# A change to a kernel

A Trainium2 kernel in raw Bass. Each change is traced through the code before it is run; then its result is given, and at the end why.

## The inputs

The reference program's inputs, by name, type and shape:

~~~text
x: float32 [625, 768]
src: int32 [20625]
dst: int32 [20625]
L0_gnn_W: float32 [768, 768]
L0_gnn_b: float32 [768]
L0_ffn_norm1_w: float32 [768]
L0_ffn_norm3_w: float32 [768]
L0_ffn_gate_w: float32 [8, 768]
L0_ffn_w1: float32 [8, 1024, 768]
L0_ffn_b1: float32 [8, 1024]
L0_ffn_w2: float32 [8, 768, 1024]
L0_ffn_b2: float32 [8, 768]
L0_ffn_w3: float32 [8, 1024, 768]
L0_ffn_b3: float32 [8, 1024]
L0_ffn_fc1_w: float32 [2048, 768]
L0_ffn_fc1_b: float32 [2048]
L0_ffn_fc2_w: float32 [768, 2048]
L0_ffn_fc2_b: float32 [768]
L1_gnn_W_fc: float32 [64, 64]
L1_gnn_attn_l: float32 [12, 64]
L1_gnn_attn_r: float32 [12, 64]
L1_gnn_W_res: float32 [64, 64]
L1_ffn_norm_w: float32 [768]
L1_ffn_router_w: float32 [8, 768]
L1_ffn_gate_w: float32 [8, 1536, 768]
L1_ffn_up_w: float32 [8, 1536, 768]
L1_ffn_down_w: float32 [8, 768, 1536]
~~~

## The kernel

This version passes the check below. Parts that the changes do not touch are left out, as marked.

~~~python
import concourse.bass as bass
from concourse import mybir
from contextlib import ExitStack
F32 = mybir.dt.float32
F16 = mybir.dt.float16
BF16 = mybir.dt.bfloat16
I32 = mybir.dt.int32
ALU = mybir.AluOpType
ACT = mybir.ActivationFunctionType
AX = mybir.AxisListType
T, D, H = 625, 768, 12
HD = D // H
# ... lines 13 to 15 left out
P, NT = 125, 5
KC = D // 128
# ... lines 18 to 24 left out
RING = 4
WS = 64.0
NEG = -1e30
BANK = 512
# ... lines 29 to 36 stand in the diff
        self.wide = D * (3 if gated else 2)
        self.cols = self.wide + (2 if bias else 0)
        self.raw = [sem(f"{name}_unit_loaded{r}") for r in range(RING)]
        self.hi = sem(f"{name}_unit_high")
# ... lines 41 to 54 left out
def bass_gnn_moe_stack(nc, x, src, dst, gnn_w, vecs, gate0, gate1, units0, units_s, units1,
                       bias_out, w_heads, attn_lr, out):
    ctx = ExitStack()
    with ctx:
        def sb(name, shape, dt=F32):
            return ctx.enter_context(nc.sbuf_tensor(name, shape, dt))
        def sem(name):
            return ctx.enter_context(nc.semaphore(name))
# ... lines 63 to 69 left out
        big = sb("big", [128, 7500])
        ext = sb("ext", [128, 6500])
# ... lines 72 to 74 left out
        wh = sb("wh", [128, RING, 3 * D], F16)
        wl = sb("wl", [128, RING, 3 * D], F16)
        ident = sb("ident", [128, 128])
# ... lines 78 to 100 left out
        cols = sb("cols", [P, 12, NT])
        a12 = sb("a12", [P, 2, NT, H + 1])
        region = lambda t, a, n: t[:, a:a + n]
        xf = xfb[:, :, 0:D]
        ft = xfb[:, :, :].rearrange("p t (h e) -> p t h e", h=H)
        tD = region(big, 0, KC * T).rearrange("p (c n) -> p c n", c=KC)
# ... lines 107 to 113 stand in the diff
        xTl = region(big, 3840, 768).bitcast(F16).rearrange("p (c n) -> p c n", c=KC)
        sbuf = region(big, 4608, 512).rearrange("p (s n) -> p s n", s=2)
        tbuf = region(big, 5120, 512).rearrange("p (s n) -> p s n", s=2)
        hh = region(big, 5632, 256).bitcast(F16).rearrange("p (s n) -> p s n", s=2)
        hl = region(big, 5888, 256).bitcast(F16).rearrange("p (s n) -> p s n", s=2)
# ... lines 119 to 124 stand in the diff
        relu2 = wh[0:P, :, :].rearrange("p a n -> p (a n)").bitcast(F32)[:, 0:NT * T]\
            .rearrange("p (s n) -> p s n", s=NT)
        wl32 = wl[:, :, :].rearrange("p a n -> p (a n)").bitcast(F32)
        junk = wl32[0:P, 0:T]
        wheads = wl32[:, 640:896]
        alr = ext[0:P, 0:2 * D].rearrange("p (a n) -> p a n", a=2)
        prod = ext[0:P, 1536:1536 + 2 * D].rearrange("p (a n) -> p a n", a=2)
        rows = ext[0:P, 0:6 * D].rearrange("p (s k n) -> p s k n", s=2, k=3)
        raw = [raw01[:, 0, :], raw01[:, 1, :], region(ext, 0, 3 * D + 2), region(ext, 2400, 3 * D + 2)]
        iota16 = sb("iota16", [P, T], F16)
        ps = ctx.enter_context(nc.psum_tensor("ps", [128, 8 * BANK], F32))
        def bank(b, n=1):
# ... lines 137 to 142 stand in the diff
        s_edge = sem("s_edge")
        s_wg = sem("s_wg")
        s_vec = [sem(f"s_vec{i}") for i in range(2)]
        s_small = sem("s_small")
        s_zero = sem("s_zero")
# ... lines 148 to 157 left out
        s_rowsok = sem("s_rowsok")
        s_tp = sem("s_tp")
        s_tpe = sem("s_tpe")
        s_hmm = sem("s_hmm")
# ... lines 162 to 176 stand in the diff
        s_lg = sem("s_lg")
        s_lge = sem("s_lge")
        s_lx = sem("s_lx")
# ... lines 180 to 206 left out
        s_tpa = sem("s_tpa")
# ... lines 208 to 226 left out
        def ffn_sync(sp, ph, n_pass, routed):
# ... lines 228 to 232 left out
            def load(i, e, u):
# ... lines 234 to 238 left out
                sp.dma_start(raw[u % RING][:, 0:ph.cols], unit).then_inc(ph.raw[u % RING], 16)
# ... lines 240 to 246 left out
        def ffn_pool(pool, ph, n_pass):
# ... lines 248 to 253 left out
            with pool.Fori(0, n_pass) as i:
# ... lines 255 to 261 left out
                pool.sem_inc(ph.yfree, 1)
        def ffn_scalar(act, ph, n_pass):
            half = ph.n // 2
            def high(i, u):
                g = i * ph.ic + u
                act.wait_ge(ph.raw[u % RING], i * (16 * ph.ic // RING) + 16 * (u // RING) + 16)
                act.wait_ge(ph.down, g + 1)
                if ph.bias:
                    nc.scalar.activation(bsm[:, u % RING, 0:1], raw[u % RING][:, ph.wide:ph.wide + 1], ACT.Copy)
                nc.scalar.activation(wh[:, u % RING, 0:ph.wide], raw[u % RING][:, 0:ph.wide], ACT.Copy,
                                     scale=WS).then_inc(ph.hi, 1)
            def x_high(i):
                for k in range(3):
                    act.wait_ge(ph.xt, i * 3 + k + 1)
                    src_ = bank(6 + k % 2).rearrange("p (c n) -> p c n", c=2)[:, :, 0:ph.n]
                    nc.scalar.activation(xTh[:, 2 * k:2 * k + 2, 0:ph.n], src_, ACT.Copy).then_inc(ph.xhi, 1)
# ... lines 278 to 280 left out
            with act.Fori(0, n_pass) as i:
                for u in range(ph.ic):
# ... lines 283 to 291 left out
                    nc.scalar.activation(sbuf[:, u % 2, 0:ph.n], a, ACT.Silu, bias=bias,
                                         scale=1.0 / WS).then_inc(ph.silu, 1)
# ... lines 294 to 296 left out
                nc.scalar.activation(yrows[0:half, 0, :], ps[0:half, 0:D], ACT.Copy,
                                     scale=1.0 / WS).then_inc(ph.ya, 1)
        def ffn_vector(dve, ph, n_pass):
            half = ph.n // 2
            def low(i, u):
                g = i * ph.ic + u
                dve.wait_ge(ph.hi, g + 1 + RING)
                if ph.bias and ph.gated:
                    nc.vector.tensor_scalar(bsm[:, u % RING, 1:2], raw[u % RING][:, ph.wide + 1:ph.wide + 2],
                                            WS, None, ALU.mult)
                nc.vector.scalar_tensor_tensor(
                    out=wl[:, u % RING, 0:ph.wide], in0=raw[u % RING][:, 0:ph.wide], scalar=WS,
                    in1=wh[:, u % RING, 0:ph.wide], op0=ALU.mult, op1=ALU.subtract).then_inc(ph.lo, 1)
            def x_low(i):
                for k in range(3):
                    dve.wait_ge(ph.xhi, i * 3 + k + 1)
                    src_ = bank(6 + k % 2).rearrange("p (c n) -> p c n", c=2)[:, :, 0:ph.n]
                    nc.vector.tensor_tensor(xTl[:, 2 * k:2 * k + 2, 0:ph.n], src_,
                                            xTh[:, 2 * k:2 * k + 2, 0:ph.n], ALU.subtract).then_inc(ph.xlo, 1)
# ... lines 316 to 318 left out
            with dve.Fori(0, n_pass) as i:
                for u in range(ph.ic):
# ... lines 321 to 323 left out
                    s_ = sbuf[:, u % 2, 0:ph.n]
                    h_, l_ = hh[:, u % 2, 0:ph.n], hl[:, u % 2, 0:ph.n]
                    if ph.gated:
                        gate = bank(4 + u % 2)[:, 256:256 + ph.n]
                        t_ = tbuf[:, u % 2, 0:ph.n]
                        if ph.bias:
                            dve.wait_ge(ph.lo, g + 1 + RING)
                            nc.vector.scalar_tensor_tensor(out=t_, in0=gate, scalar=bsm[:, u % RING, 1:2],
                                                           in1=s_, op0=ALU.add, op1=ALU.mult).then_inc(ph.hseq, 1)
                        else:
                            nc.vector.tensor_tensor(t_, gate, s_, ALU.mult).then_inc(ph.hseq, 1)
                        dve.wait_ge(ph.hseq, g * 2 + 1)
                        nc.vector.tensor_scalar(h_, t_, 1.0 / WS, None, ALU.mult).then_inc(ph.hseq, 1)
                        dve.wait_ge(ph.hseq, g * 2 + 2)
                        nc.vector.scalar_tensor_tensor(out=l_, in0=t_, scalar=1.0 / WS, in1=h_, op0=ALU.mult,
                                                       op1=ALU.subtract).then_inc(ph.h, 1)
                    else:
                        nc.vector.tensor_copy(h_, s_).then_inc(ph.hseq, 1)
                        dve.wait_ge(ph.hseq, g + 1)
                        nc.vector.tensor_tensor(l_, s_, h_, ALU.subtract).then_inc(ph.h, 1)
# ... lines 344 to 346 left out
                nc.vector.tensor_scalar(yrows[0:half, 1, :], ps[0:half, 2 * BANK:2 * BANK + D], 1.0 / WS, None,
                                        ALU.mult).then_inc(ph.yv, 1)
        def ffn_tensor(pe, ph, n_pass):
# ... lines 350 to 356 left out
            def rows_transposed(k, wait):
                if wait is not None:
# ... lines 359 to 407 left out
        def head_cols(rows_, j, q, width=HD):
            c = j * (2 * width) + width * q
            return rows_[:, c:c + width] if isinstance(c, int) else rows_[:, bass.ds(c, width)]
        def lagged(op, j, m, lag, first):
            if m >= lag:
                op(j, m - lag)
            elif not first:
                op(j - 1, m - lag + 10)
        @block.sync
        def _(sp):
# ... lines 418 to 426 left out
            sp.wait_ge(s_const, C_ZERO)
            sp.dma_start(x_slots.rearrange("(t p) d -> p t d", p=128),
                         raw01[:, 0:1, 0:D].to_broadcast([128, NTAB * B // 128, D])).then_inc(s_zero, 16)
            sp.dma_start(x_shared.rearrange("(t p) d -> p t d", p=GS // 2),
                         raw01[0:GS // 2, 0:1, 0:D].to_broadcast([GS // 2, 2 * NG + 2, D])).then_inc(s_zero, 16)
            sp.dma_start(y_slots[NE * B:NPMAX * B, :].rearrange("(t p) d -> p t d", p=128),
                         raw01[:, 0:1, 0:D].to_broadcast([128, (NPMAX - NE) * B // 128, D])).then_inc(s_zero, 16)
            sp.wait_ge(s_zero, 48)
# ... lines 435 to 438 left out
            sp.wait_ge(s_rowsok, R_XF0)
            sp.dma_start(x_shared[0:T, :].rearrange("(t p) d -> p t d", p=P), xf[:, :, :]).then_inc(s_lx, 16)
# ... lines 441 to 456 left out
        def _(pool):
            for ph in (ph_s, ph_0, ph_1):
                pool.sem_inc(ph.hi, RING)
                pool.sem_inc(ph.lo, RING)
                pool.sem_inc(ph.down, RING)
                pool.sem_inc(ph.h, 2)
                pool.sem_inc(ph.ya, 1)
                pool.sem_inc(ph.yv, 1)
# ... lines 465 to 472 stand in the diff
            nc.gpsimd.iota(iota16[:, :], pattern=[[1, T]], base=0, channel_multiplier=0,
                           allow_small_or_imprecise_dtypes=True).then_inc(s_const, 1)
            nc.gpsimd.memset(raw01[:, 0, 0:D], 0.0).then_inc(s_const, 1)
            nc.gpsimd.memset(ident[:, :], 0.0).then_inc(s_const, 1)
            nc.gpsimd.memset(ones[:, :], 1.0).then_inc(s_const, 1)
            pool.wait_ge(s_const, 4)
            nc.gpsimd.affine_select(out=ident[:, :], in_=ident[:, :], compare_op=ALU.not_equal, fill=1.0, base=0,
                                    pattern=[[-1, 128]], channel_multiplier=1).then_inc(s_const, 1)
            nc.gpsimd.affine_select(out=tri[:, :], in_=ones[0:P, 0:P], compare_op=ALU.is_gt, fill=0.0, base=0,
                                    pattern=[[1, P]], channel_multiplier=-1).then_inc(s_const, 1)
            for k, (base, step) in enumerate(((0, 1), (0, B), ((NE - 1) * B, -B))):
                nc.gpsimd.iota(cst8[:, k, :, :], pattern=[[0, NT], [step, NE]], base=base, channel_multiplier=0,
                               allow_small_or_imprecise_dtypes=True).then_inc(s_const, 1)
            nc.gpsimd.iota(tabf[:, 0, :, :], pattern=[[1, NTAB], [0, NE]], base=-NE, channel_multiplier=0,
                           allow_small_or_imprecise_dtypes=True).then_inc(s_const, 1)
            nc.gpsimd.iota(tab1[:, 0, :], pattern=[[1, NTAB + 1]], base=0, channel_multiplier=0,
                           allow_small_or_imprecise_dtypes=True).then_inc(s_const, 1)
            def scatter(layer):
                pool.wait_ge(s_slot, layer + 1)
                pool.wait_ge(s_zero, 48)
                for k in range(2):
                    for t in range(NT):
                        pool.indirect_dma_start(
                            out=x_slots, out_offset=bass.IndirectOffsetOnAxis(ap=slots_i[:, k, t:t + 1], axis=0),
                            in_=xf[:, t, :], in_offset=None).then_inc(s_scat, 16)
                pool.wait_ge(s_scat, (layer + 1) * 16 * 2 * NT)
            def gather(layer):
                for t in range(NT):
                    s = t % 2
                    if t >= 2 or layer:
                        pool.wait_ge(s_add, layer * NT + t - 1 if t >= 2 else NT)
                    for k in range(2):
                        pool.indirect_dma_start(
                            out=rows[:, s, k, :], out_offset=None, in_=y_slots,
                            in_offset=bass.IndirectOffsetOnAxis(ap=slots_i[:, k, t:t + 1], axis=0)
                        ).then_inc(s_gat[s], 16)
# ... lines 509 to 514 stand in the diff
            fence(pool, F_ROUTE0)
            ffn_pool(pool, ph_s, NG)
            fence(pool, F_SHARED)
            ffn_pool(pool, ph_0, passes(pool))
# ... lines 519 to 521 left out
            with pool.Fori(0, H * NT // 10) as j:
                for m in range(10):
                    n = j * 10 + m
                    pool.wait_ge(s_ge, n + 1 + NT)
                    nc.gpsimd.tensor_tensor(prob[:, m % 5, :], prob[:, m % 5, :], cds[:, m % 5, :],
                                            ALU.mult).then_inc(s_pc, 1)
# ... lines 528 to 534 left out
        def _(act):
# ... lines 536 to 546 left out
            def transposed_out():
                for c in range(1, KC, 2):
                    act.wait_ge(s_tp, KC * (count["tpa"] // 3) + c + 1)
                    nc.scalar.activation(tD[:, c, :].rearrange("p (t n) -> p t n", t=NT),
                                         tiles5(bank(6, 2), 128), ACT.Copy).then_inc(s_tpa, 1)
                    count["tpa"] += 1
# ... lines 553 to 562 left out
            for i in range(NT):
                act.wait_ge(s_cT, i + 1)
                nc.scalar.activation(cds[:, i, :].rearrange("p (k n) -> p k n", k=NT),
                                     tiles5(bank(4 + 2 * (i % 2), 2), P), ACT.Copy).then_inc(s_cda, 1)
            root()
            fence(act, F_GRAPH)
# ... lines 569 to 596 stand in the diff
                act.wait_ge(s_lge, count_route[0] + 1)
                nc.scalar.activation(sm[:, 1, :, :], sm[:, 0, :, :], ACT.Exp).then_inc(s_sel, 1)
                count_route[0] += 1
            count_route = [0]
# ... lines 601 to 616 left out
            def clamp(j, m):
# ... lines 618 to 623 left out
                ab = ps[0:P, q * 1024:q * 1024 + T]
                nc.scalar.activation(relu1[:, m % 5, :], ab, ACT.Relu, scale=-1.0,
                                     bias=cols[:, 2 + q, m % 5:m % 5 + 1])
                nc.scalar.activation(relu2[:, m % 5, :], ab, ACT.Relu, scale=-0.2,
                                     bias=cols[:, 4 + q, m % 5:m % 5 + 1]).then_inc(s_r, 1)
# ... lines 629 to 642 stand in the diff
                    lagged(odd_out, j, m, 4, first)
                    lagged(gexp, j, m, 2, first)
                    clamp(j, m)
            gat_turn(0, True)
            with act.Fori(1, H // 2) as j:
# ... lines 648 to 661 left out
        def _(dve):
# ... lines 663 to 675 left out
            def layernorm():
# ... lines 677 to 683 left out
                nc.vector.tensor_scalar(rs[:, 0, :], mv[:, :, 1], 1e-5, None, ALU.add).then_inc(s_var, 1)
# ... lines 685 to 689 left out
            def rmsnorm(eps, v, n_vec):
                nc.vector.tensor_scalar(rs[:, 2, :], rs[:, 3, :], 1.0, None, ALU.mult).then_inc(s_var, 1)
# ... lines 692 to 700 left out
                ins.then_inc(s_rowsok, 1)
            def transposed_out():
                for c in range(0, KC, 2):
                    dve.wait_ge(s_tp, KC * (count["tp"] // 3) + c + 1)
                    nc.vector.tensor_copy(tD[:, c, :].rearrange("p (t n) -> p t n", t=NT),
                                          tiles5(bank(4, 2), 128)).then_inc(s_tpe, 1)
                    count["tp"] += 1
            dve.wait_ge(s_edge, 32)
            nc.vector.tensor_copy(edges_f[:, :, :], edges_i[:, :, :])
            dve.wait_ge(s_x, 16)
            layernorm()
# ... lines 712 to 721 stand in the diff
                    dve.wait_ge(s_cmm, c - EU + 1)
                for a in range(2):
                    col = edges_f[:, a, bass.ds(c, 1)] if not isinstance(c, int) else edges_f[:, a, c:c + 1]
# ... lines 725 to 733 left out
            nc.vector.tensor_copy(CT[:, 4, 4 * P:T], bank(6)[0:P, 0:P]).then_inc(s_ctv, 1)
# ... lines 735 to 740 left out
            nc.vector.tensor_scalar(rs[:, 0, :], rs[:, 0, :], 1.0, None, ALU.add).then_inc(s_var, 1)
# ... lines 742 to 748 left out
            nc.vector.memset(dot[0:1, 0:1], 0.0).then_inc(s_rowsok, 1)
            for i in range(NT):
                dve.wait_ge(s_agg, i + 1)
                step(nc.vector.tensor_tensor(z[:, i, :], ps[0:P, (i % 2) * 1024:(i % 2) * 1024 + D], xf[:, i, :],
                                             ALU.add))
                nc.vector.scalar_tensor_tensor(out=xres[:, i, :], in0=z[:, i, :], scalar=dinv[:, i:i + 1],
                                               in1=xres[:, i, :], op0=ALU.mult, op1=ALU.add).then_inc(s_aggv, 1)
            dve.wait_ge(s_aggv, NT)
# ... lines 757 to 797 stand in the diff
                bc = lambda a: a.unsqueeze(2).to_broadcast([P, NT, NE])
                per_t = lambda a: a.unsqueeze(1).to_broadcast([P, NT, NE])
                tmp, p, oh, sel, cand = sm[:, 0], sm[:, 1], [sm[:, 2], sm[:, 3]], sm[:, 4], sm[:, 5]
                p2, slot = sm[:, 6], sm[:, 7]
                top, best = rs[:, 0, :], rs[:, 1, :]
                dve.wait_ge(s_lg, layer + 1)
                lg = bank(0)[0:P, 0:NT * NE].rearrange("p (t e) -> p t e", t=NT)
                step(nc.vector.tensor_reduce(top, lg, AX.X, ALU.max))
                nc.vector.tensor_tensor(tmp, lg, bc(top), ALU.subtract).then_inc(s_lge, 1)
                dve.wait_ge(s_sel, layer + 1)
# ... lines 808 to 821 left out
                nc.vector.tensor_tensor(sel, oh[0], oh[1], ALU.add).then_inc(s_rd, 1)
                if layer == 0:
# ... lines 824 to 827 left out
                    nc.vector.tensor_tensor(cmb[:, :, 0:NE], tmp, cand, ALU.add).then_inc(s_cm, 1)
                dve.wait_ge(s_rk, layer + 1)
# ... lines 830 to 834 left out
                at = 1
                for k, d in enumerate((1, 2, 4)):
                    step(nc.vector.tensor_copy(s8[:, 2 + k, :], s8[:, at, :]))
                    step(nc.vector.tensor_tensor(s8[:, 2 + k, d:NE], s8[:, at, d:NE], s8[:, at, 0:NE - d], ALU.add))
                    at = 2 + k
# ... lines 840 to 861 left out
            def combine(layer):
                if layer == 0:
                    dve.wait_ge(s_cmT, 1)
                    nc.vector.tensor_copy(cmbT[:, :].rearrange("e (t n) -> e t n", t=NT),
                                          tiles5(bank(0, 2), NE + 1)).then_inc(s_cmTv, 1)
                for t in range(NT):
# ... lines 868 to 880 left out
                    nc.vector.tensor_tensor(xres[:, t, :], xres[:, t, :], z[:, t, :], ALU.add).then_inc(s_add, 1)
            rmsnorm(1e-5, 0, 32)
            dve.wait_ge(s_rowsok, R_XF0)
# ... lines 884 to 896 left out
            nc.vector.memset(ft[:, :, :, HD:HD + 1], 1.0).then_inc(s_rowsok, 1)
            transposed_out()
            for n in range(NT * KC):
                dve.wait_ge(s_ft, n + 1)
                t, c = divmod(n, KC)
                nc.vector.tensor_copy(ft[:, t, 2 * c:2 * c + 2, 0:HD],
                                      bank(n % 4)[0:P, 0:128].rearrange("p (h e) -> p h e", h=2)).then_inc(s_ftv, 1)
# ... lines 904 to 916 left out
            def own_row(h, q):
                col = ident[0:H, bass.ds(h, 1)] if not isinstance(h, int) else ident[0:H, h:h + 1]
                nc.vector.tensor_scalar(a1m[:, q, :], a1T, col, None, ALU.mult).then_inc(s_am, 1)
            def edge_top(h, q, t):
                nc.vector.tensor_tensor_reduce(out=junk, in0=ps[0:P, q * 1024:q * 1024 + T], in1=mask[:, t, :],
                                               scale=1.0, scalar=-3e38, op0=ALU.add, op1=ALU.max,
                                               accum_out=cols[:, q, t:t + 1]).then_inc(s_gm, 1)
            def shifts(h, q):
# ... lines 925 to 927 left out
                nc.vector.tensor_tensor(cols[:, 8, :], cols[:, q, :], a2, ALU.add).then_inc(s_gseq, 1)
                dve.wait_ge(s_gseq, h * 3 + 1)
                nc.vector.scalar_tensor_tensor(out=cols[:, 9, :], in0=cols[:, 8, :], scalar=0.2, in1=cols[:, 8, :],
                                               op0=ALU.mult, op1=ALU.max).then_inc(s_gseq, 1)
                dve.wait_ge(s_gseq, h * 3 + 2)
                nc.vector.tensor_tensor(cols[:, 2 + q, :], cols[:, 9, :], a2, ALU.subtract).then_inc(s_gseq, 1)
                nc.vector.scalar_tensor_tensor(out=cols[:, 4 + q, :], in0=a2, scalar=-0.2, in1=cols[:, 9, :],
                                               op0=ALU.mult, op1=ALU.add).then_inc(s_gb, 1)
# ... lines 936 to 942 left out
            def merge(j, m):
                n = j * 10 + m
                dve.wait_ge(s_r, n + 1 + 2 * NT)
                nc.vector.tensor_tensor(relu1[:, m % 5, :], relu1[:, m % 5, :], relu2[:, m % 5, :],
                                        ALU.min).then_inc(s_rm, 1)
            def even_out(j, m):
# ... lines 949 to 961 stand in the diff
                dve.wait_ge(s_rd, N_RD + n * 2 + 1)
                nc.vector.reciprocal(cols[:, 10 + q, t:t + 1], cols[:, 10 + q, t:t + 1]).then_inc(s_rd, 1)
                dve.wait_ge(s_rd, N_RD + n * 2 + 2)
                at = head_cols(z[:, t, :], j, q)
                nc.vector.scalar_tensor_tensor(out=at, in0=bank(5 + 2 * (m % 2))[0:P, 256:256 + HD],
                                               scalar=cols[:, 10 + q, t:t + 1], in1=at, op0=ALU.mult,
                                               op1=ALU.add).then_inc(s_pvv, 1)
# ... lines 969 to 984 left out
            with dve.Fori(1, H // 2) as j:
                gat_turn(j, False)
            for m in range(10, 15):
                gat_fin(H // 2 - 1, m - 5)
                if m < 14:
# ... lines 990 to 996 stand in the diff
            step(ins)
            layernorm()
            rmsnorm(1e-6, 1, 32)
            dve.wait_ge(s_rowsok, R_XF1)
            route(1)
# ... lines 1002 to 1007 left out
        def _(pe):
            count = {"tp": 0}
            def transpose_rows(rows_):
                for c in range(KC):
                    k = count["tp"]
                    done = s_tpe if c % 2 == 0 else s_tpa
                    if k >= 2:
                        pe.wait_ge(done, (k - c) // 2 + c // 2)
                    o = bank(4 + 2 * (c % 2), 2)
                    for t in range(NT):
                        ins = nc.tensor.transpose(o[:, t * 128:t * 128 + P], rows_[:, t, c * 128:(c + 1) * 128],
                                                  ident[0:P, 0:P])
                    ins.then_inc(s_tp, 1)
                    count["tp"] += 1
            def transposed(k):
                pe.wait_ge(s_tpe, 3 * k)
                pe.wait_ge(s_tpa, 3 * k)
            pe.wait_ge(s_const, C_ALL)
            pe.wait_ge(s_rowsok, R_Z0)
# ... lines 1027 to 1038 left out
            def edge_chunk(j, s, first, last):
                pe.wait_ge(s_hot, j * EU + s + 1)
                for i in range(NT):
# ... lines 1042 to 1044 left out
                    at = 5 * BANK + i * P if i < 4 else 6 * BANK
# ... lines 1046 to 1066 left out
            pe.wait_ge(s_rowsok, R_HS)
# ... lines 1068 to 1077 left out
            def weighted_rows(j, m, width):
                for k in range(NT):
                    ins = nc.tensor.matmul(bank(5 + 2 * (m % 2))[0:P, 256:256 + width], probT[:, m % 5, k, :],
                                           head_cols(xfb[:, k, :], j, m // 5, width),
                                           start=k == 0, stop=k == NT - 1)
                ins.then_inc(s_pv, 1)
            def prob_transposed(m):
                o = bank(4 + 2 * (m % 2), 2)
                for k in range(NT):
# ... lines 1087 to 1124 stand in the diff
                transpose_rows(xf)
                transposed(n_transposed)
                pe.wait_ge(s_small, 48)
                for t in range(NT):
                    for c in range(KC):
# ... lines 1130 to 1136 stand in the diff
                        ins = nc.tensor.matmul(o, ones[0:P, 0:P], sm[:, 4, k, :], start=k == 0,
                                               stop=t == NT and k == NT - 1)
# ... lines 1139 to 1145 stand in the diff
            ffn_tensor(pe, ph_0, passes(pe))
            fence(pe, F_EXP0)
            pe.wait_ge(s_cm, 1)
            for t in range(NT):
                ins = nc.tensor.transpose(bank(0, 2)[0:NE + 1, t * 128:t * 128 + P], cmb[:, t, :], ident[0:P, 0:P])
            ins.then_inc(s_cmT, 1)
            pe.wait_ge(s_cmTv, 1)
            for t in range(NT):
                if t >= 2:
                    pe.wait_ge(s_add, t - 1)
                for n0, n1 in ((0, BANK), (BANK, D)):
                    ins = nc.tensor.matmul(ps[0:P, (1 + t % 2) * 1024 + n0:(1 + t % 2) * 1024 + n1],
                                           cmbT[:, t * P:(t + 1) * P], bout[:, n0:n1], start=True, stop=True)
                ins.then_inc(s_bo, 1)
# ... lines 1160 to 1166 stand in the diff
                if n >= 4:
                    pe.wait_ge(s_fta, n - 3)
                nc.tensor.matmul(bank(n % 4)[0:P, 0:256], tD[:, c, t * P:(t + 1) * P], wheads,
# ... lines 1170 to 1175 left out
            def source_term(h, q):
                pe.wait_ge(s_am, h + 2)
                pe.wait_ge(s_r, h * NT + NT)
                for n0, n1 in ((0, BANK), (BANK, T)):
                    ins = nc.tensor.matmul(ps[0:P, q * 1024 + n0:q * 1024 + n1], ones[0:H, 0:P],
                                           a1m[:, q, n0:n1], start=True, stop=True)
                ins.then_inc(s_ab, 1)
            pe.wait_ge(s_fta, NT * KC)
            source_term(0, 0)
            def gat_transposed(j, m):
# ... lines 1186 to 1192 stand in the diff
                weighted_rows(j, m, HD + 1)
            def gat_turn(j, first):
                for m in range(10):
# ... lines 1196 to 1198 left out
                    lagged(gat_rows, j, m, 4, first)
            gat_turn(0, True)
            with pe.Fori(1, H // 2) as j:
                gat_turn(j, False)
            for m in range(10, 14):
# ... lines 1204 to 1210 stand in the diff
            fence(pe, F_EXP1)
def kernel(x, src, dst, L0_gnn_W, L0_gnn_b, L0_ffn_norm1_w, L0_ffn_norm3_w, L0_ffn_gate_w, L0_ffn_w1, L0_ffn_b1,
           L0_ffn_w2, L0_ffn_b2, L0_ffn_w3, L0_ffn_b3, L0_ffn_fc1_w, L0_ffn_fc1_b, L0_ffn_fc2_w, L0_ffn_fc2_b,
# ... lines 1214 to 1253 left out
~~~

## The check

Each version is built for the chip and then run in the instruction-level simulator with its race detector on. The run must end, and the outputs must be finite and agree with the reference within bounds. A version can fail by a data race, a semaphore race, a deadlock, NaN or inf, wrong values, a read of memory that it has not written, or a refusal by the build. The simulator fills memory that was never written with NaN and refuses most reads of bytes that still belong to an earlier tile.

## Change 1, to the kernel above

~~~diff
--- before.py
+++ after.py
@@ -29,8 +29,8 @@
 C_ZERO, C_ALL = 2, 11
 F_GRAPH, F_MHA, F_ROUTE0, F_SHARED, F_EXP0, F_LAYER0, F_GAT, F_ROUTE1, F_EXP1 = range(1, 10)
 R_Z0, R_HS, R_XN0, R_XF0, R_Z1, R_XF1 = range(1, 7)
-N_MHA = H * NT
-N_RD = N_MHA + 1
+N_ATT = H * NT
+N_RD = 1
 class Phase:
     def __init__(self, sem, name, ic, gated, bias, n, rows):
         self.ic, self.gated, self.bias, self.n, self.rows = ic, gated, bias, n, rows
@@ -107,7 +107,6 @@
         CT = big[0:P, 3750:3750 + NT * T].rearrange("p (t n) -> p t n", t=NT)
         a1T = big[0:H, 3750:4375]
         a1m = big[0:H, 4375:5625].rearrange("p (s n) -> p s n", s=2)
-        cur = big[:, 3750:5000].rearrange("p (s n) -> p s n", s=2)
         xrows = region(big, 0, 2 * D).rearrange("p (t d) -> p t d", t=2)
         yrows = region(big, 1536, 2 * D).rearrange("p (t d) -> p t d", t=2)
         xTh = region(big, 3072, 768).bitcast(F16).rearrange("p (c n) -> p c n", c=KC)
@@ -119,6 +118,13 @@
         bsm = region(big, 6144, 8).rearrange("p (s n) -> p s n", s=RING)
         wg = region(ext, 0, KC * D).rearrange("p (c n) -> p c n", c=KC)
         hot = ext[0:P, 4608:4608 + 1875].bitcast(F16).rearrange("p (s a n) -> p s a n", s=EU, a=2)
+        vst = region(big[0:P, :], 0, 3840).bitcast(F16).rearrange("p (t h e) -> p t h e", t=NT, h=H)
+        sides = region(big, 3840, 1875).bitcast(F16).rearrange("p (s q n) -> p s q n", s=3, q=2)
+        outT = region(big, 5715, T)
+        outn = big[0:P, 6340:6340 + NT * HD].rearrange("p (t e) -> p t e", t=NT)
+        pT = ext[0:P, 0:6250].bitcast(F16).rearrange("p (s q k n) -> p s q k n", s=2, q=2, k=NT)
+        ident16 = sb("ident16", [128, 128], F16)
+        both = sb("both", [128, HD])
         prob = ext[0:P, 0:NT * T].rearrange("p (s n) -> p s n", s=NT)
         probT = ext[0:P, NT * T:2 * NT * T].rearrange("p (s k n) -> p s k n", s=NT, k=NT)
         relu1 = raw01[0:P, :, :].rearrange("p a n -> p (a n)")[:, 0:NT * T].rearrange("p (s n) -> p s n", s=NT)
@@ -137,6 +143,13 @@
             return ps[:, b * BANK:(b + n) * BANK]
         def tiles5(two_banks, parts):
             return two_banks[0:parts, 0:NT * 128].rearrange("p (t n) -> p t n", t=NT)[:, :, 0:P]
+        prob32 = relu1
+        def score_bank(m, n0=0, n1=T):
+            at = (0, 1, 0, 0, 1)[m % 5] * 1024
+            return ps[0:P, at + n0:at + n1]
+        def side_bank(s, t=None):
+            v = bank(2, 2).bitcast(F16)[:, s * NT * 128:(s + 1) * NT * 128].rearrange("p (t n) -> p t n", t=NT)
+            return v[:, :, 0:P] if t is None else v[:, t, 0:P]
         s_const = sem("s_const")
         s_fence = sem("s_fence")
         s_x = sem("s_x")
@@ -162,15 +175,24 @@
         s_hev = sem("s_hev")
         s_agg = sem("s_agg")
         s_aggv = sem("s_aggv")
-        s_cur = sem("s_cur")
-        s_curv = sem("s_curv")
-        s_hd = sem("s_hd")
+        s_vh = sem("s_vh")
+        s_vl = sem("s_vl")
+        s_sides = sem("s_sides")
+        s_sidea = sem("s_sidea")
+        s_sidev = sem("s_sidev")
+        s_mT = sem("s_mT")
+        s_mTh = sem("s_mTh")
+        s_mTl = sem("s_mTl")
+        s_mpv = sem("s_mpv")
+        s_mout = sem("s_mout")
+        s_mback = sem("s_mback")
+        s_mrec = sem("s_mrec")
+        s_mfin = sem("s_mfin")
+        s_madd = sem("s_madd")
         s_s = sem("s_s")
         s_mx = sem("s_mx")
-        s_mxn = sem("s_mxn")
         s_exp = sem("s_exp")
         s_pT = sem("s_pT")
-        s_pTe = sem("s_pTe")
         s_pv = sem("s_pv")
         s_pvv = sem("s_pvv")
         s_rd = sem("s_rd")
@@ -465,8 +487,11 @@
                 pool.sem_inc(ph.yfree, 1)
             for s_ in (s_ge, s_pT, s_pv, s_rm):
                 pool.sem_inc(s_, NT)
-            for s_ in (s_exp, s_pTe, s_pvv):
+            for s_ in (s_exp, s_pvv):
                 pool.sem_inc(s_, 2)
+            for s_ in (s_mTl, s_mfin, s_madd):
+                pool.sem_inc(s_, 1)
+            pool.sem_inc(s_mpv, 2 * NT)
             pool.sem_inc(s_evv, 1)
             pool.sem_inc(s_eva, 1)
             pool.sem_inc(s_r, 2 * NT)
@@ -509,6 +534,10 @@
                     if layer == 0:
                         pool.dma_start(rows[:, s, 2, :], y_shared[t * P:(t + 1) * P, :]).then_inc(s_gat[s], 16)
             fence(pool, F_GRAPH)
+            with pool.Fori(0, H) as h:
+                pool.wait_ge(s_mfin, h + 2)
+                at = z[:, :, bass.ds(h * HD, HD)]
+                nc.gpsimd.tensor_tensor(at, at, outn, ALU.add).then_inc(s_madd, 1)
             fence(pool, F_MHA)
             pool.wait_ge(s_lx, 16)
             scatter(0)
@@ -569,28 +598,47 @@
             root()
             squares()
             root()
-            transposed_out()
+            act.wait_ge(s_rowsok, R_XN0)
+            for t in range(NT):
+                nc.scalar.activation(vst[:, t, :, 0:HD], xf[:, t, :].rearrange("p (h e) -> p h e", h=H),
+                                     ACT.Copy).then_inc(s_vh, 1)
+            act.wait_ge(s_zero, 48)
+            def sides_out(h, q):
+                act.wait_ge(s_sides, h + 1)
+                for s, scale in ((0, 0.5), (1, 0.25)):
+                    ins = nc.scalar.activation(sides[:, s, q, :].rearrange("p (t n) -> p t n", t=NT),
+                                               side_bank(s), ACT.Copy, scale=scale)
+                ins.then_inc(s_sidea, 1)
             def exp(j, m):
-                n = j * 10 + m
-                act.wait_ge(s_mx, n + 1)
-                act.wait_ge(s_pT, n + 1)
-                nc.scalar.activation(prob[:, m % 5, :], ps[0:P, (m % 2) * 1024:(m % 2) * 1024 + T], ACT.Exp,
+                act.wait_ge(s_mx, j * 10 + m + 1)
+                nc.scalar.activation(prob32[:, m % 2, :], score_bank(m), ACT.Exp,
                                      bias=cols[:, m // 5, m % 5:m % 5 + 1],
                                      accum_out=cols[:, 2 + m // 5, m % 5:m % 5 + 1]).then_inc(s_exp, 1)
-            def prob_out(j, m):
-                n = j * 10 + m
-                act.wait_ge(s_pT, n + 1 + NT)
-                act.wait_ge(s_pv, n + 1)
-                nc.scalar.activation(probT[:, m % 5, :, :], tiles5(bank(4 + 2 * (m % 2), 2), P), ACT.Copy)\
-                    .then_inc(s_pTe, 1)
-            def mha_turn(j, first):
+            def high(j, m):
+                q, t = divmod(m, 5)
+                act.wait_ge(s_mT, j * 10 + m + 1)
+                act.wait_ge(s_mpv, j * 10 + 5 * q + 5)
+                nc.scalar.activation(pT[:, 0, q, :, t * P:(t + 1) * P], tiles5(bank(4, 2), P), ACT.Copy)\
+                    .then_inc(s_mTh, 1)
+            def sum_out(j, m):
+                act.wait_ge(s_mpv, j * 10 + 5 * (m // 5) + 10)
+                nc.scalar.activation(outT, bank(6, 2)[:, 0:T], ACT.Copy).then_inc(s_mout, 1)
+            def mha_turn(j, first, last):
                 for m in range(10):
-                    lagged(prob_out, j, m, 1, first)
+                    q, t = divmod(m, 5)
+                    if t == NT - 1 and not (first and q == 0):
+                        sum_out(j, m)
+                    lagged(high, j, m, 1, first)
                     exp(j, m)
-            mha_turn(0, True)
-            with act.Fori(1, H // 2) as j:
-                mha_turn(j, False)
-            prob_out(H // 2 - 1, 9)
+                    if t == 2 and not (last and q == 1):
+                        sides_out(j * 2 + q + 1, 1 - q)
+            sides_out(0, 0)
+            mha_turn(0, True, False)
+            with act.Fori(1, H // 2 - 1) as j:
+                mha_turn(j, False, False)
+            mha_turn(H // 2 - 1, False, True)
+            high(H // 2 - 1, 9)
+            sum_out(H // 2, 0)
             fence(act, F_MHA)
             def route():
                 transposed_out()
@@ -629,14 +677,14 @@
             def gexp(j, m):
                 n = j * 10 + m
                 act.wait_ge(s_rm, n + 1 + NT)
-                act.wait_ge(s_pT, N_MHA + n + 1)
+                act.wait_ge(s_pT, n + 1)
                 nc.scalar.activation(prob[:, m % 5, :], relu1[:, m % 5, :], ACT.Exp, scale=-1.0).then_inc(s_ge, 1)
             def odd_out(j, m):
                 if m % 2 == 0:
                     return
                 n = j * 10 + m
-                act.wait_ge(s_pT, N_MHA + n + 1 + NT)
-                act.wait_ge(s_pv, N_MHA + n + 1)
+                act.wait_ge(s_pT, n + 1 + NT)
+                act.wait_ge(s_pv, n + 1)
                 nc.scalar.activation(probT[:, m % 5, :, :], tiles5(bank(6, 2), P), ACT.Copy).then_inc(s_eva, 1)
             def gat_turn(j, first):
                 for m in range(10):
@@ -712,10 +760,13 @@
             nc.vector.memset(a12[:, :, :, :], 0.0).then_inc(s_rowsok, 1)
             transposed_out()
             dve.wait_ge(s_vec[0], 16)
+            dve.wait_ge(s_const, C_ALL)
+            nc.vector.tensor_copy(ident16[:, :], ident[:, :])
+            for a in range(2):
+                nc.vector.tensor_copy(both[64 * a:64 * a + 64, :], ident[64 * a:64 * a + 64, 64 * a:64 * a + 64])
             for t in range(NT):
                 ins = nc.vector.tensor_tensor(xres[:, t, :], xres[:, t, :], vec[:, 0, :], ALU.add)
             step(ins)
-            dve.wait_ge(s_const, C_ALL)
             def one_hot(j, s, first=False):
                 c = j * EU + s
                 if not first:
@@ -757,41 +808,53 @@
             fence(dve, F_GRAPH)
             layernorm()
             rmsnorm(1e-5, 1, 16)
-            transposed_out()
-            def chunk(j, scale, s):
-                from_ = tD[:, bass.ds(j, 1), :].rearrange("p a n -> p (a n)") if not isinstance(j, int) \
-                    else tD[:, j, :]
-                return nc.vector.tensor_scalar(cur[:, s, :], from_, scale, None, ALU.mult)
+            for t in range(NT):
+                dve.wait_ge(s_vh, t + 1)
+                nc.vector.tensor_tensor(vst[:, t, :, HD:2 * HD], xf[:, t, :].rearrange("p (h e) -> p h e", h=H),
+                                        vst[:, t, :, 0:HD], ALU.subtract).then_inc(s_vl, 1)
+            def side_out(h, q):
+                dve.wait_ge(s_sidea, h + 1)
+                nc.vector.tensor_scalar(sides[:, 2, q, :].rearrange("p (t n) -> p t n", t=NT), side_bank(2),
+                                        0.25, None, ALU.mult).then_inc(s_sidev, 1)
             def top(j, m):
-                n = j * 10 + m
-                dve.wait_ge(s_s, n + 1)
-                nc.vector.tensor_reduce(cols[:, m // 5, m % 5:m % 5 + 1],
-                                        ps[0:P, (m % 2) * 1024:(m % 2) * 1024 + T], AX.X, ALU.max,
+                dve.wait_ge(s_s, j * 10 + m + 1)
+                nc.vector.tensor_reduce(cols[:, m // 5, m % 5:m % 5 + 1], score_bank(m), AX.X, ALU.max,
                                         negate=True).then_inc(s_mx, 1)
-            def fin(j, m):
-                n = j * 10 + m
+            def low(j, m):
                 q, t = divmod(m, 5)
-                dve.wait_ge(s_pv, n + 1 + NT)
-                nc.vector.reciprocal(cols[:, 4 + q, t:t + 1], cols[:, 2 + q, t:t + 1]).then_inc(s_rd, 1)
-                dve.wait_ge(s_rd, n + 1)
-                at = head_cols(z[:, t, :], j, q)
-                nc.vector.scalar_tensor_tensor(out=at, in0=bank(5 + 2 * (m % 2))[0:P, 256:256 + HD],
-                                               scalar=cols[:, 4 + q, t:t + 1], in1=at, op0=ALU.mult,
-                                               op1=ALU.add).then_inc(s_pvv, 1)
-            def mha_turn(j, first):
-                chunk(j, 1.0, 0)
-                chunk(j, HD ** -0.5, 1).then_inc(s_cur, 1)
+                dve.wait_ge(s_mTh, j * 10 + m + 1)
+                nc.vector.tensor_tensor(pT[:, 1, q, :, t * P:(t + 1) * P], tiles5(bank(4, 2), P),
+                                        pT[:, 0, q, :, t * P:(t + 1) * P], ALU.subtract).then_inc(s_mTl, 1)
+            def sums_inverted(h, q):
+                dve.wait_ge(s_exp, h * 5 + 7)
+                nc.vector.reciprocal(cols[:, 4 + q, :], cols[:, 2 + q, :]).then_inc(s_mrec, 1)
+            def fin(h, q):
+                dve.wait_ge(s_mback, h + 1)
+                dve.wait_ge(s_mrec, h + 1)
+                dve.wait_ge(s_madd, h + 1)
+                nc.vector.tensor_tensor(outn, bank(6)[0:P, 0:NT * HD].rearrange("p (t e) -> p t e", t=NT),
+                                        cols[:, 4 + q, :].unsqueeze(2).to_broadcast([P, NT, HD]), ALU.mult)\
+                    .then_inc(s_mfin, 1)
+            def mha_turn(j, first, last):
                 for m in range(10):
+                    q, t = divmod(m, 5)
+                    if t == 0 and not first:
+                        fin(j * 2 + q - 2, q)
                     top(j, m)
-                    lagged(fin, j, m, 2, first)
-            dve.wait_ge(s_tpa, 2 * 3)
-            dve.wait_ge(s_tpe, 2 * 3)
-            mha_turn(0, True)
-            with dve.Fori(1, H // 2) as j:
-                mha_turn(j, False)
-            fin(H // 2 - 1, 8)
-            fin(H // 2 - 1, 9)
-            dve.wait_ge(s_pvv, N_MHA + 2)
+                    if t == 3 and not (last and q == 1):
+                        side_out(j * 2 + q + 1, 1 - q)
+                    lagged(low, j, m, 1, first)
+                    if t == 1 and not (first and q == 0):
+                        sums_inverted(j * 2 + q - 1, 1 - q)
+            side_out(0, 0)
+            mha_turn(0, True, False)
+            with dve.Fori(1, H // 2 - 1) as j:
+                mha_turn(j, False, False)
+            mha_turn(H // 2 - 1, False, True)
+            fin(H - 2, 0)
+            low(H // 2 - 1, 9)
+            sums_inverted(H - 1, 1)
+            fin(H - 1, 1)
             fence(dve, F_MHA)
             def route(layer):
                 transposed_out()
@@ -949,13 +1012,13 @@
                 if m % 2:
                     return
                 n = j * 10 + m
-                dve.wait_ge(s_pT, N_MHA + n + 1 + NT)
-                dve.wait_ge(s_pv, N_MHA + n + 1)
+                dve.wait_ge(s_pT, n + 1 + NT)
+                dve.wait_ge(s_pv, n + 1)
                 nc.vector.tensor_copy(probT[:, m % 5, :, :], tiles5(bank(4, 2), P)).then_inc(s_evv, 1)
             def gat_fin(j, m):
                 n = j * 10 + m
                 q, t = divmod(m, 5)
-                dve.wait_ge(s_pv, N_MHA + n + 1 + NT)
+                dve.wait_ge(s_pv, n + 1 + NT)
                 nc.vector.tensor_scalar(cols[:, 10 + q, t:t + 1],
                                         bank(5 + 2 * (m % 2))[0:P, 256 + HD:257 + HD], 1e-37, None, ALU.max)\
                     .then_inc(s_rd, 1)
@@ -990,7 +1053,7 @@
                     even_out(H // 2 - 1, m - 4)
                 if m < 11:
                     merge(H // 2 - 1, m - 1)
-            dve.wait_ge(s_pvv, 2 * N_MHA + 2)
+            dve.wait_ge(s_pvv, N_ATT + 2)
             for t in range(NT):
                 ins = nc.vector.scalar_tensor_tensor(out=xres[:, t, :], in0=z[:, t, :], scalar=0.0,
                                                      in1=xres[:, t, :], op0=ALU.max, op1=ALU.add)
@@ -1087,38 +1150,77 @@
                     ins = nc.tensor.transpose(o[0:P, k * 128:k * 128 + P], prob[:, m % 5, k * P:(k + 1) * P],
                                               ident[0:P, 0:P])
                 ins.then_inc(s_pT, 1)
-            pe.wait_ge(s_rowsok, R_XN0)
-            transpose_rows(xf)
-            def scores(j, m):
-                n = j * 10 + m
+            pe.wait_ge(s_vl, NT)
+            def sides_transposed(h):
+                for s, (e0, e1) in enumerate(((0, 2 * HD), (0, HD), (HD, 2 * HD))):
+                    for t in range(NT):
+                        for a in range(1 if s == 0 else 2):
+                            rows_ = vst[:, t, bass.ds(h, 1), e0:e1].rearrange("p a e -> p (a e)") \
+                                if not isinstance(h, int) else vst[:, t, h, e0:e1]
+                            ins = nc.tensor.transpose(side_bank(s, t)[a * HD:a * HD + e1 - e0, :], rows_,
+                                                      ident16[0:P, 0:P])
+                ins.then_inc(s_sides, 1)
+            def scores(j, m, last):
                 q, t = divmod(m, 5)
-                pe.wait_ge(s_exp, n + 1)
+                if t == 0:
+                    pe.wait_ge(s_sidev, j * 2 + q + 1)
+                if t == 4 and not (last and q == 1):
+                    pe.wait_ge(s_sidev, j * 2 + q + 2)
+                else:
+                    pe.wait_ge(s_exp, j * 10 + m + (1, 1, 1, 2, 1)[t])
                 for n0, n1 in ((0, BANK), (BANK, T)):
-                    ins = nc.tensor.matmul(ps[0:P, (m % 2) * 1024 + n0:(m % 2) * 1024 + n1],
-                                           cur[64 * q:64 * q + 64, 1, t * P:(t + 1) * P],
-                                           cur[64 * q:64 * q + 64, 0, n0:n1], start=True, stop=True)
+                    for s in (1, 2):
+                        ins = nc.tensor.matmul(score_bank(m, n0, n1), sides[:, 0, q, t * P:(t + 1) * P],
+                                               sides[:, s, q, n0:n1], start=s == 1, stop=s == 2)
                 ins.then_inc(s_s, 1)
             def mha_transposed(j, m):
                 n = j * 10 + m
                 pe.wait_ge(s_exp, n + 3)
-                pe.wait_ge(s_pTe, n + 1)
-                pe.wait_ge(s_pvv, n + 1)
-                prob_transposed(m)
-            def mha_rows(j, m):
-                pe.wait_ge(s_pTe, j * 10 + m + 3)
-                weighted_rows(j, m, HD)
-            def mha_turn(j, first):
-                pe.wait_ge(s_cur, j + 1)
+                pe.wait_ge(s_mTl, n + 1)
+                for k in range(NT):
+                    ins = nc.tensor.transpose(bank(4, 2)[0:P, k * 128:k * 128 + P],
+                                              prob32[:, m % 2, k * P:(k + 1) * P], ident[0:P, 0:P])
+                ins.then_inc(s_mT, 1)
+            def weighted_chunk(h, q, k):
+                if k == 0:
+                    pe.wait_ge(s_mfin, h + 1)
+                    pe.wait_ge(s_mTl, h * 5 + 6)
+                v = vst[:, k, bass.ds(h, 1), :].rearrange("p a e -> p (a e)") if not isinstance(h, int) \
+                    else vst[:, k, h, :]
+                for s in range(2):
+                    for n0, n1 in ((0, BANK), (BANK, T)):
+                        ins = nc.tensor.matmul(bank(6, 2)[:, n0:n1], v, pT[:, s, q, k, n0:n1],
+                                               start=k == 0 and s == 0, stop=k == NT - 1 and s == 1)
+                ins.then_inc(s_mpv, 1)
+            def sum_back(h):
+                pe.wait_ge(s_mout, h + 1)
+                for t in range(NT):
+                    ins = nc.tensor.matmul(bank(6)[0:P, t * HD:(t + 1) * HD], outT[:, t * P:(t + 1) * P],
+                                           both[:, :], start=True, stop=True)
+                ins.then_inc(s_mback, 1)
+            def mha_turn(j, first, last):
                 for m in range(10):
-                    scores(j, m)
+                    q, t = divmod(m, 5)
+                    h = j * 2 + q
+                    scores(j, m, last)
+                    if t == 2 and not (last and q == 1):
+                        pe.wait_ge(s_exp, j * 10 + m + 2)
+                        sides_transposed(h + 1)
                     lagged(mha_transposed, j, m, 1, first)
-                    lagged(mha_rows, j, m, 2, first)
-            mha_turn(0, True)
-            with pe.Fori(1, H // 2) as j:
-                mha_turn(j, False)
+                    if not (first and q == 0):
+                        for k in ((), (0, 1), (2,), (3, 4), ())[t]:
+                            weighted_chunk(h - 1, 1 - q, k)
+                        if t == NT - 1:
+                            sum_back(h - 1)
+            sides_transposed(0)
+            mha_turn(0, True, False)
+            with pe.Fori(1, H // 2 - 1) as j:
+                mha_turn(j, False, False)
+            mha_turn(H // 2 - 1, False, True)
             mha_transposed(H // 2 - 1, 9)
-            mha_rows(H // 2 - 1, 8)
-            mha_rows(H // 2 - 1, 9)
+            for k in range(NT):
+                weighted_chunk(H - 1, 1, k)
+            sum_back(H - 1)
             fence(pe, F_MHA)
             def route(layer, n_transposed, ok):
                 pe.wait_ge(s_rowsok, ok)
@@ -1130,7 +1232,7 @@
                         ins = nc.tensor.matmul(bank(0)[0:P, t * NE:(t + 1) * NE], tD[:, c, t * P:(t + 1) * P],
                                                gates[:, layer, c, :], start=c == 0, stop=c == KC - 1)
                 ins.then_inc(s_lg, 1)
-                pe.wait_ge(s_rd, 60 + 1 if layer == 0 else N_RD + 2 * N_MHA + 1)
+                pe.wait_ge(s_rd, 1 if layer == 0 else N_RD + 2 * N_ATT + 1)
                 for t in range(NT + 1):
                     o = bank(0)[0:P, 64 + t * NE:64 + (t + 1) * NE] if t < NT else bank(0)[0:P, 128:128 + NE]
                     for k in range(min(t, NT)):
@@ -1139,7 +1241,7 @@
                     if t < NT:
                         ins = nc.tensor.matmul(o, tri[:, :], sm[:, 4, t, :], start=t == 0, stop=True)
                 ins.then_inc(s_rk, 1)
-            route(0, 3, R_XF0)
+            route(0, 2, R_XF0)
             fence(pe, F_ROUTE0)
             ffn_tensor(pe, ph_s, NG)
             fence(pe, F_SHARED)
@@ -1160,7 +1262,7 @@
             fence(pe, F_LAYER0)
             pe.wait_ge(s_rowsok, R_Z1)
             transpose_rows(z)
-            transposed(4)
+            transposed(3)
             pe.wait_ge(s_al, 16 * 6)
             for n in range(NT * KC):
                 t, c = divmod(n, KC)
@@ -1186,7 +1288,7 @@
                 n = j * 10 + m
                 pe.wait_ge(s_pc, n + 1)
                 pe.wait_ge(s_eva if m % 2 else s_evv, j * 5 + m // 2 + 1)
-                pe.wait_ge(s_pvv, N_MHA + n + 1)
+                pe.wait_ge(s_pvv, n + 1)
                 prob_transposed(m)
             def gat_rows(j, m):
                 pe.wait_ge(s_eva if m % 2 else s_evv, j * 5 + m // 2 + 2)
@@ -1204,7 +1306,7 @@
                 if m < 13:
                     gat_transposed(H // 2 - 1, m - 3)
                 gat_rows(H // 2 - 1, m - 4)
-            route(1, 5, R_XF1)
+            route(1, 4, R_XF1)
             fence(pe, F_GAT)
             fence(pe, F_ROUTE1)
             ffn_tensor(pe, ph_1, passes(pe))
~~~

### Trace

1. Hunks in order.
- Constants: `N_MHA` becomes `N_ATT` (60); `N_RD` goes from 61 to 1.
- Views: `cur` goes. `vst`, `sides`, `outT`, `outn` lie in `big`, `pT` in `ext`; new `ident16`, `both`. `prob32` is `relu1` (in `raw01`). `score_bank` uses banks 0-3, `side_bank` banks 2-3 as F16.
- Semaphores: five out, fourteen in; new initial counts s_mTl 1, s_mfin 1, s_madd 1, s_mpv 10.
- Pool: a loop adding `outn` to `z`.
- ACT, DVE, PE: the MHA part is rewritten, one transposed copy of `xf` fewer.
- GAT and routes: offsets of s_pT, s_pv, s_pvv, s_rd and the `transposed` counts.

2. Layout. `vst` is 5*12*128 = 7680 F16 = 3840 words, at 0..3840. `sides` is 3*2*625 = 3750 F16 = 1875 words, to 5715. `outT` runs to 6340 and `outn` (320) to 6660, below 7500. `pT` is 2*2*5*625 = 12500 F16 = 6250 words, below 6500. No overlap. The two new tensors add 512 B per partition; the total cannot be formed.

3. Who used those bytes? `CT`, `tD`, `wg`, `hot` belong to the graph part, before F_GRAPH. The fence body and PE's F_GRAPH line are left out. `prob32` shares bytes with the zero source of three DMAs; `act.wait_ge(s_zero, 48)` covers all three before the first exp.

4. Side transposes. `side_bank(s, t)` starts at F16 column 640s+128t. For s=1, t=3 that is 1024, exactly the start of bank 3, so no output crosses a bank. The maximum is 1920 of 2048. Does the odd count 125 hurt? The Trainium skill (PSUM) says a 2-byte transpose writes pairs and zeroes the half-word after an odd end. That is column 125 of a 128 pitch, never read. Output starts are 4-byte aligned, dtype F16 on both sides, and a=1 lands on partitions 64..127. All 128 partitions of each side are written.

5. Values. Side 0 is (hi; lo)*0.5, side 1 (hi; hi)*0.25, side 2 (lo; lo)*0.25. Two K=128 matmuls sum to (hi+lo)(hi+lo)*0.125, and 64 ** -0.5 is 0.125. Start is on s=1 for each bank piece separately. Correct.

6. `ident16` and `both` are DVE copies made after `s_const >= C_ALL`; PE first reads `ident16` after `s_vl >= NT`, a later DVE increment. `both` reads later still. `both` is the 64-identity twice, so `sum_back` adds the hi and lo halves.

7. Score banks. Pairs by t: 0-1, 2-3, 0-1, 0-1, 2-3. s_exp starts at 2.
- n=0: needs 1, and s_sidev 1; so the first sides have left banks 2-3 before t=1.
- t=2: needs n+1, so exp n-2 (t=0) is done.
- Sides of h+1: wait n+2 at t=2, so exp of t=1 has left banks 2-3.
- t=3: reuses 0-1 at once, waits n+2, exp of t=2 done.
- t=4: waits s_sidev h+2. `side_out` follows s_sidea, so both readers have left.
- Next t=0: n+1 covers old t=3. Next t=1: covers old t=4.
- Last head, t=4: waits only n+1, but no sides were written and exp of t=1 is older.
ACT and DVE reads of the side banks are serialised by s_sidea, so no two engines meet in a bank.

8. `sides[:, :, q]` reuse: sides of h+1 overwrite those of h-1. PE issued all scores of h-1 before the transposes that raise s_sides, and the skill (TensorE) states matmuls complete in program order. Closed.

9. `exp` lost its s_pT wait. Can exp n overwrite `prob32[n%2]` before its transpose? `lagged(high, ..., 1)` precedes it and waits s_mT >= n, so transposes through n-1 are done. n-2 is covered.

10. Banks 4-5. Transpose n waits s_mTl >= n+1: lows through n-1 done. Low n waits s_mTh n+1. One user at a time. Chunk k=4 goes to 512..637, bank 5.

11. `pT` reuse. `high` of head h waits s_mpv >= 5h+5; minus 10 that is 5(h-1) chunks, heads through h-2, the ones on the same q. `weighted_chunk(h)` waits s_mTl >= 5h+6 = 1+5(h+1), all lows of h.

12. Banks 6-7. Chunk 0 of h waits s_mfin h+1, fins through h-1. `sum_out` at head h, t=4, waits 5h+10, heads through h-1. `sum_back` waits s_mout, overwrites bank 6 with five separate start=True products in disjoint columns; nothing accumulates, so cleared bits do no harm. `fin` waits s_mback, s_mrec and s_madd. `outT` reuse is behind the next head's chunks, which PE runs after `sum_back`.

13. Is there a cycle? Trip for head h.
- t=1: PE chunk 0 of h-1 needs fin(h-2), run by DVE at t=0 of h, which needs sum_back(h-2), already issued at t=4 of h-1.
- t=2: PE scores, waits exp t=1, side transposes, then transpose t=1. ACT high t=1 follows, then exp t=2, sides_out. DVE top t=2 comes before low t=1.
- t=3: scores after exp t=2; DVE top t=3 then side_out, which needs only sides_out.
- t=4: scores after side_out; ACT sum_out needs chunks 3,4 issued by PE at t=3; then transpose t=3 lets high proceed.
All needs point backwards. First turn: fins skipped, s_mfin 1 serves head 0. Middle head 6: fin(4) waits s_mback 5 and s_madd 5, which starts at 1 plus adds 0..3.

14. Tail. ACT high 59, then sum_out waits 60+10 = 70 = 10+60. DVE fin(10) waits s_mback 11, low 59, sums_inverted(11) waits s_exp 62, fin(11). PE chunk 0 waits s_mfin 12 = 1+11 and s_mTl 61. All reached.

15. Pool: wait h+2 on s_mfin means fin(h) is done; fin(h+1) waits the add of h. SBUF operands only, legal for GPSIMD. Who orders the last add (h=11) with later DVE use of `z`? No wait names s_madd 13; only `fence(pool, F_MHA)` stands between. The fence body is left out, so whether it drains the engine cannot be read. This remains the weakest place. DVE's last MHA write is `outn`, not `z`, so the lost s_pvv wait is not missed for itself.

16. DVE same-engine read of reciprocals: s_mrec is waited. `sums_inverted` for h follows all five exps: 5h+7 = 2+5(h+1). The accumulator columns are rewritten two heads later, behind tops of that head.

17. Later counts. s_pT, s_pv, s_pvv are no longer raised in MHA, so dropping the offset 60 keeps the GAT distances; final wait N_ATT+2 = 62. s_rd: route 0 raises 1, GAT 120, route 1 waits 1+120+1 = 122. Transposed copies: graph 1, route 0 2, GAT 3, route 1 4, matching the arguments 2, 3, 4.

18. Dynamic slices: `vst[:, t, bass.ds(h, 1), ...]` is in range to 11, as sides stop at h+1 = 11. On PE it now also serves as stationary operand; the Trainium skill does not say that this is barred.

19. Weighing. Every printed wait counts out. The riskiest new access in the printed loop is the side transposes into banks 2-3, closed by `pe.wait_ge(s_exp, j * 10 + m + 2)`. The residual risk is the last pool add, which rests on the unseen fence. A pass is expected.

Verdict before the run: it passes the check (chance of passing: 77 in 100).

### Result

The version was refused by the build.

~~~text
AssertionError: matmul with a register-addressed operand needs every operand at partition 0; out starts at partition 64
  line 1070, in bass_gnn_moe_stack: @block.tensor
  line 1218, in _: mha_turn(j, False, False)
  line 1208, in mha_turn: sides_transposed(h + 1)
  line 1160, in sides_transposed: ins = nc.tensor.transpose(side_bank(s, t)[a * HD:a * HD + e1 - e0, :], rows_,
~~~

## Trying a fix

The build refuses a TensorE instruction that has a register-addressed operand while its output starts at partition 64. In `sides_transposed`, sides 1 and 2 write `side_bank(s, t)[a * HD:a * HD + e1 - e0, :]`, which for `a` = 1 starts at 64, since `HD` is 768 / 12. Its input is `vst[:, t, bass.ds(h, 1), e0:e1]` when `h` comes from `pe.Fori`. The call chain 1218, 1208, 1160 is that loop; `sides_transposed(0)` and `mha_turn(0, True, False)`, with integer `h`, were already built. The change set it off through its doubled transposes inside `with pe.Fori(1, H // 2 - 1) as j:`. A repair has to supply constant addresses or outputs at partition 0. Unrolling this loop on PE alone keeps the stacked K=128 operands and all counts; separate 64-row sides would give up the stacking.

~~~diff
--- before.py
+++ after.py
@@ -1215,5 +1215,5 @@
             sides_transposed(0)
             mha_turn(0, True, False)
-            with pe.Fori(1, H // 2 - 1) as j:
+            for j in range(1, H // 2 - 1):
                 mha_turn(j, False, False)
             mha_turn(H // 2 - 1, False, True)
~~~

Turns 1 to 4 on PE now take the integer branches of `sides_transposed` and `weighted_chunk`, the same form that the build accepted for turn 0, so no register-addressed operand meets partition 64. Waits and increments keep their values and order against the loops of the other engines. New is a longer PE program. A hidden fault may show next, above all the last `s_madd` add behind `fence(pool, F_MHA)`, whose body is left out. A pass is likelier than not. Chance of passing: 77 in 100.

The patched version passed the check.

The run confirms that the build accepts these transposes with integer addresses. The patch cures the fault: no `bass.ds` operand is left beside an output at partition 64. It gives up the rolled form of turns 1 to 4 on PE, while the other engines keep theirs. The order behind `fence(pool, F_MHA)` drew no report, but its body stays unseen; the patched version was not run on a chip.

## Why change 1 failed

The deciding rule comes from the build's message, and it judges the operands of one instruction together: a register-addressed one requires partition 0 for all. Before the change, `chunk` copied the `bass.ds(j, 1)` slice of `tD` into `cur` on DVE. The MHA score matmul could then read `cur[64 * q:64 * q + 64, ...]` at static addresses, even inside the loop.

On a chip. The build refuses this version, so no program exists and nothing reaches a chip.

The trace in hindsight. Step 4 stopped short. It wrote "a=1 lands on partitions 64..127", which is true, and tested bank crossing, the odd count, alignment, dtype and coverage. Step 18 looked at `vst[:, t, bass.ds(h, 1), ...]` for range and for its use as the stationary operand. Neither step put the dynamic input beside the output's start partition, although both are arguments of one `nc.tensor.transpose`. Step 19 named the side transposes as the riskiest access but weighed only their bank wait, and expected a pass.

The removed `chunk` and `cur` gave a hint, and so did the printed PE use of `head_cols(xfb[:, k, :], j, m // 5, width)`, where every operand starts at partition 0.

The last pool add that steps 15 and 19 left open is unchanged in the patched version, which passed.

To carry over. When a matmul or transpose moves into a `Fori` with a `bass.ds` operand, check the start partition of its output and of every other operand on the dynamic trip: this builder requires partition 0 for all of them, though it accepted the same output at 64 with an integer index.
